# A change to a kernel

A Trainium2 kernel in raw Bass. Each change is traced through the code before it is run; then its result is given, and at the end why.

## The inputs

From the reference program:

~~~python
kernel_name = 'mk_xattn_ffn_d1_seqx_r8_8b2222'
~~~

The reference program's inputs, by name, type and shape:

~~~text
x: float32 [8, 128, 128]
ctx_1024: float32 [8, 120, 128]
L0_xattn_Wq: float32 [128, 128]
L0_xattn_bq: float32 [128]
L0_xattn_Wk: float32 [128, 128]
L0_xattn_bk: float32 [128]
L0_xattn_Wv: float32 [128, 128]
L0_xattn_bv: float32 [128]
L0_ffn_gate_w: float32 [8, 128]
L0_ffn_w1: float32 [8, 512, 128]
L0_ffn_w2: float32 [8, 128, 512]
L0_ffn_w3: float32 [8, 512, 128]
~~~

## The kernel

This version passes the check below.

~~~python
from contextlib import ExitStack
import concourse.bass as bass
from concourse import mybir
F32 = mybir.dt.float32
BF16 = mybir.dt.bfloat16
F16 = mybir.dt.float16
I32 = mybir.dt.int32
U32 = mybir.dt.uint32
ALU = mybir.AluOpType
ACT = mybir.ActivationFunctionType
AX = mybir.AxisListType
P = 128
def build(nc, x, ctxT, small, bv, w1T, w3T, w2T, out):
    B, S, D = x.shape
    C = ctxT.shape[1] // B
    E = small.shape[1] - 3 * D - 2
    H = w1T.shape[1] // E
    HC = H // P
    assert S == P and D == P and E == 8 and 4 * P <= 512 and H == 512
    G, TG = 2, B // 2
    TOK = B * S
    K2 = 2
    NPAIR = K2 * B
    NT = K2 * TOK // P + E + 2
    EPS = 1e-5
    SCALE = float(D) ** -0.5
    DR = D + K2
    tok_rows = nc.dram_tensor("tok_rows", [TOK, DR], F32, kind="Internal").ap()
    with ExitStack() as ctx:
        def sb(name, shape, dt=F32):
            return ctx.enter_context(nc.sbuf_tensor(name, shape, dt))
        def sem(name):
            return ctx.enter_context(nc.semaphore(name))
        bank = [ctx.enter_context(nc.psum_tensor(f"bank{i}", [P, 512], F32)) for i in range(8)]
        x_sb = sb("x_sb", [P, B, D])
        ctxT_sb = sb("ctxT_sb", [P, B, C])
        small_sb = sb("small_sb", [P, 3 * D + E + 2])
        wq_sb, wk_sb, wv_sb = (small_sb[:, c * D:(c + 1) * D] for c in range(3))
        gwT_sb = small_sb[:, 3 * D:3 * D + E]
        bq_sb = small_sb[:, 3 * D + E:3 * D + E + 1]
        bk_sb = small_sb[:, 3 * D + E + 1:3 * D + E + 2]
        bv_sb = sb("bv_sb", [P, D])
        w1_sb = sb("w1_sb", [P, E * H])
        w3_sb = sb("w3_sb", [P, E * H])
        w2_sb = sb("w2_sb", [P, E * H])
        ident = sb("ident", [P, P])
        before = sb("before", [P, P], BF16)
        ones = sb("ones", [P, P], BF16)
        iota_lane = sb("iota_lane", [P, P], BF16)
        iota_tile = sb("iota_tile", [P, NT], I32)
        iota_step = sb("iota_step", [P, E], I32)
        token_id = sb("token_id", [P, B])
        iota_raw = sb("iota_raw", [P, P + B + NT + 1], I32)
        iota_tilef = sb("iota_tilef", [P, NT])
        spare_row = sb("spare_row", [P, 1])
        minus_half = sb("minus_half", [P, B])
        zeros8 = sb("zeros8", [P, E])
        warm = sb("warm", [P, 1])
        stats = sb("stats", [P, 2, B, 6])
        meanvar = sb("meanvar", [P, 2, B, 2])
        vareps = sb("vareps", [P, 2, B])
        rstd = sb("rstd", [P, 2, B])
        xb = sb("xb", [P, B, D])
        xn = sb("xn", [P, B, D])
        xnT = sb("xnT", [P, B, P])
        qT = sb("qT", [P, B, P])
        kT = sb("kT", [P, B, C])
        v_sb = sb("v_sb", [C, B, D])
        smax = sb("smax", [P, B])
        nmax = sb("nmax", [P, B])
        probs = sb("probs", [P, B, C])
        psums = sb("psums", [P, B])
        rsum = sb("rsum", [P, B])
        pT = sb("pT", [C, B, P])
        x1 = sb("x1", [P, B, D])
        tok = sb("tok", [P, B, DR])
        x2n = tok[:, :, 0:D]
        x2nT = sb("x2nT", [P, B, P])
        gate = sb("gate", [P, B, E])
        top = sb("top", [P, B, 8])
        topi = sb("topi", [P, B, 8], U32)
        vdiff = sb("vdiff", [P, B])
        vexp = sb("vexp", [P, B])
        vden = sb("vden", [P, B])
        oh = sb("oh", [P, K2, B, E])
        member = sb("member", [P, B + 1, E], BF16)
        pick = sb("pick", [P, K2, B, E])
        rankf = sb("rankf", [P, K2, B])
        ranki = sb("ranki", [P, K2, B], I32)
        rtile = sb("rtile", [P, K2, B], I32)
        slane = sb("slane", [P, K2, B])
        lane_oh = sb("lane_oh", [P, K2, B, P], F16)
        over = sb("over", [P, E, E])
        ntile = sb("ntile", [P, E])
        tend = sb("tend", [P, E])
        tbase = sb("tbase", [P, E])
        pickt = sb("pickt", [P, K2, B, E])
        ptile = sb("ptile", [P, K2, B])
        stile = sb("stile", [P, K2, B])
        tile_oh = sb("tile_oh", [P, K2, B, 2, NT], F16)
        passed = sb("passed", [P, NT, E])
        expf = sb("expf", [P, NT])
        expc = sb("expc", [P, NT])
        pack2 = sb("pack2", [P, NT // 2])
        expert4 = sb("expert4", [P, NT // 2 - 1], I32)
        tcount = sb("tcount", [P, 1], I32)
        npairs_less3 = sb("npairs_less3", [P, 1], I32)
        slot_id = sb("slot_id", [P, NT])
        second_w = sb("second_w", [P, NT])
        first_w = sb("first_w", [P, NT])
        empty = sb("empty", [P, NT])
        spare = sb("spare", [P, NT])
        gather_id = sb("gather_id", [P, NT], U32)
        add_id = sb("add_id", [P, NT], U32)
        wpart = sb("wpart", [P, NT])
        slot_w = sb("slot_w", [P, NT])
        gid = [sb(f"gid{p}", [P, 1], U32) for p in range(2)]
        aid = [sb(f"aid{p}", [P, 1], U32) for p in range(2)]
        xg = [sb(f"xg{p}", [P, DR]) for p in range(2)]
        xgT = [sb(f"xgT{p}", [P, P]) for p in range(2)]
        sil = [sb(f"sil{p}", [P, H]) for p in range(2)]
        hid = [sb(f"hid{p}", [P, H]) for p in range(2)]
        hidT = [sb(f"hidT{p}", [P, H]) for p in range(2)]
        y_sb = [sb(f"y_sb{p}", [P, D]) for p in range(2)]
        ps_turn, ps_q, ps_k, ps_v, ps_s, ps_pT, ps_av, ps_rank = bank
        ps_gate = [ps_q, ps_k]
        ps_rank = [ps_pT, ps_rank]
        ps_fill = ps_v
        ps_xT, ps_y, ps_hT = bank[0], bank[3], bank[6]
        ps_a, ps_b = [bank[1], bank[2]], [bank[4], bank[5]]
        s_x = [sem(f"s_x_in{g}") for g in range(G)]
        s_small, s_bv = sem("s_small"), sem("s_bv")
        s_ctx = sem("s_ctx")
        s_w1, s_w3, s_w2 = sem("s_w1"), sem("s_w3"), sem("s_w2")
        s_raw = sem("s_raw")
        s_const = sem("s_const")
        s_ones, s_zero, s_warm = sem("s_ones"), sem("s_zero"), sem("s_warm")
        s_stat, s_mv, s_eps, s_rstd, s_xb = (sem(n) for n in ("s_stat", "s_mv", "s_eps", "s_rstd", "s_xb"))
        s_xn, s_x2n = sem("s_xn"), sem("s_x2n")
        s_turn, s_xnT = sem("s_turn"), sem("s_xnT")
        s_q, s_qT, s_k, s_kT, s_v, s_vsb = (sem(n) for n in ("s_q", "s_qT", "s_k", "s_kT", "s_v", "s_vsb"))
        s_score, s_smax, s_nmax, s_probs, s_rsum = (
            sem(n) for n in ("s_score", "s_smax", "s_nmax", "s_probs", "s_rsum"))
        s_pTp, s_pT, s_av, s_x1 = (sem(n) for n in ("s_pTp", "s_pT", "s_av", "s_x1"))
        s_turn2, s_x2nT, s_gate = sem("s_turn2"), sem("s_x2nT"), sem("s_gate")
        s_stored, s_rows = sem("s_stored"), sem("s_rows")
        s_vd, s_ve, s_pw = sem("s_vd"), sem("s_ve"), sem("s_pw")
        s_mem, s_rank, s_route = sem("s_mem"), sem("s_rank"), sem("s_route")
        s_slane, s_tile, s_fill, s_tab, s_ids, s_slot = (
            sem(n) for n in ("s_slane", "s_tile", "s_fill", "s_tab", "s_ids", "s_slot"))
        s_lane = [sem(f"s_lane{g}") for g in range(G)]
        s_ready = sem("s_ready")
        s_gid, s_aid, s_gat = sem("s_gid"), sem("s_aid"), [sem(f"s_gat{p}") for p in range(2)]
        s_xT, s_xgT, s_a, s_b, s_sil, s_hid, s_hT, s_hidT, s_y, s_ysb, s_add = (
            sem(n) for n in ("s_xT", "s_xgT", "s_a", "s_b", "s_sil", "s_hid", "s_hT", "s_hidT",
                             "s_y", "s_ysb", "s_add"))
        s_wpart, s_wsel = sem("s_wpart"), sem("s_wsel")
        def grp(t, g):
            return t[:, g * TG:(g + 1) * TG]
        def pairs_of(eng):
            eng.wait_ge(s_tab, 1)
            return eng.value_load(npairs_less3[0:1, 0:1], min_val=TOK * K2 // P // 2 - 3,
                                  max_val=(NT - 2) // 2 - 3) + 3
        CHOICES = (1, 0)
        def lanes_of(eng, g):
            for c in CHOICES:
                for t in range(g * TG, (g + 1) * TG):
                    eng.tensor_scalar(lane_oh[:, c, t, :], iota_lane[:, :], slane[:, c, t:t + 1], None,
                                      ALU.is_equal).then_inc(s_lane[g], 1)
        block = ctx.enter_context(nc.Block())
        @block.sync
        def _(sp):
            xv = x.rearrange("b s d -> s b d")
            cv = ctxT.rearrange("d (b c) -> d b c", b=B)
            sp.dma_start(grp(x_sb, 0), grp(xv, 0)).then_inc(s_x[0], 16)
            sp.dma_start(small_sb[:, :], small).then_inc(s_small, 16)
            sp.dma_start(ctxT_sb[:, :, :], cv).then_inc(s_ctx, 16)
            sp.dma_start(grp(x_sb, 1), grp(xv, 1)).then_inc(s_x[1], 16)
            sp.dma_start(bv_sb[:, :], bv.rearrange("(o d) -> o d", o=1).broadcast_to([P, D])).then_inc(s_bv, 16)
            half = E * H // 2
            for w_sb, w, s_w in ((w1_sb, w1T, s_w1), (w3_sb, w3T, s_w3), (w2_sb, w2T, s_w2)):
                for c in range(2):
                    sp.dma_start(w_sb[:, c * half:(c + 1) * half], w[:, c * half:(c + 1) * half]).then_inc(s_w, 16)
            rows = tok_rows.rearrange("(b s) d -> s b d", s=S)
            base_rows = out[0:TOK, :].rearrange("(b s) d -> s b d", s=S)
            for g in range(G):
                sp.wait_ge(s_x1, (g + 1) * TG)
                sp.dma_start(grp(base_rows, g), grp(x1, g)).then_inc(s_stored, 16)
            sp.dma_start(out[TOK:TOK + P, :], x1[:, 0, :]).then_inc(s_stored, 16)
            sp.wait_ge(s_x2n, B)
            sp.wait_ge(s_pw, 3)
            sp.dma_start(rows, tok[:, :, :]).then_inc(s_rows, 16)
            sp.wait_ge(s_stored, 48)
            sp.wait_ge(s_rows, 16)
        @block.gpsimd
        def _(pool):
            nc.gpsimd.memset(ident[:, :], 0.0).then_inc(s_raw, 1)
            nc.gpsimd.memset(before[:, :], 1.0).then_inc(s_raw, 1)
            nc.gpsimd.memset(minus_half[:, :], -0.5).then_inc(s_const, 1)
            pool.wait_ge(s_raw, 2)
            nc.gpsimd.affine_select(out=ident[:, :], in_=ident[:, :], compare_op=ALU.not_equal, fill=1.0,
                                    base=0, pattern=[[-1, P]], channel_multiplier=1).then_inc(s_const, 1)
            nc.gpsimd.affine_select(out=before[:, :], in_=before[:, :], compare_op=ALU.is_gt, fill=0.0,
                                    base=0, pattern=[[1, P]], channel_multiplier=-1).then_inc(s_const, 1)
            def rsqrt(n, g):
                k = n * G + g
                pool.wait_ge(s_const, 1)
                pool.wait_ge(s_eps, k + 1)
                nc.gpsimd.tensor_tensor(grp(rstd[:, n], g), grp(vareps[:, n], g), minus_half[:, 0:TG],
                                        ALU.pow).then_inc(s_rstd, 1)
            rsqrt(0, 0)
            for at, n, pattern, b, m in ((0, P, [[1, P]], 0, 0), (P, B, [[P, B]], P, 1),
                                         (P + B, NT, [[1, NT]], 0, 0), (P + B + NT, 1, [[0, 1]], TOK + P, 1)):
                nc.gpsimd.iota(iota_raw[:, at:at + n], pattern=pattern, base=b,
                               channel_multiplier=m).then_inc(s_raw, 1)
            for t, pattern, b, m in ((iota_tile, [[1, NT]], 0, 0), (iota_step, [[P, E]], 0, 0)):
                nc.gpsimd.iota(t[:, :], pattern=pattern, base=b, channel_multiplier=m).then_inc(s_const, 1)
            rsqrt(0, 1)
            pool.wait_ge(s_raw, 6)
            for t, at in ((iota_lane, 0), (token_id, P), (iota_tilef, P + B), (spare_row, P + B + NT)):
                nc.gpsimd.tensor_copy(t[:, :], iota_raw[:, at:at + t.shape[1]]).then_inc(s_const, 1)
            pool.wait_ge(s_bv, 16)
            for g in range(G):
                pool.wait_ge(s_x[g], 16)
                nc.gpsimd.tensor_tensor(grp(xb, g), grp(x_sb, g), bv_sb[:, :].unsqueeze(1).broadcast_to([P, TG, D]),
                                        ALU.add).then_inc(s_xb, 1)
            rsqrt(1, 0)
            rsqrt(1, 1)
            pool.wait_ge(s_slane, 1)
            lanes_of(nc.gpsimd, 0)
            def gather(p, ids):
                pool.wait_ge(s_rows, 16)
                nc.gpsimd.indirect_dma_start(
                    xg[p][:, :], None, tok_rows[:, :],
                    bass.IndirectOffsetOnAxis(ap=ids, axis=0)).then_inc(s_gat[p], 16)
            pool.wait_ge(s_ids, 1)
            for p in range(2):
                gather(p, gather_id[:, p:p + 1])
            def add_tile(i, p, free=True):
                pool.wait_ge(s_ids, 2)
                if free:
                    pool.wait_ge(s_add, 16 * i)
                nc.gpsimd.tensor_copy(aid[p][:, :], add_id[:, bass.ds(i, 1)]).then_inc(s_aid, 1)
                pool.wait_ge(s_ysb, i + 1)
                pool.wait_ge(s_aid, i + 1)
                pool.sem_inc(s_ready, 1)
                nc.gpsimd.indirect_dma_start(
                    out[:, :], bass.IndirectOffsetOnAxis(ap=aid[p][:, 0:1], axis=0), y_sb[p][:, :], None,
                    compute_op=ALU.add).then_inc(s_add, 16)
            def gather_next(i, p, gathers):
                pool.wait_ge(s_gat[p], gathers)
                nc.gpsimd.tensor_copy(gid[p][:, :], gather_id[:, bass.ds(i, 1)]).then_inc(s_gid, 1)
                pool.wait_ge(s_xT, i - 1)
                pool.wait_ge(s_wsel, i - 1)
                pool.wait_ge(s_gid, i - 1)
                pool.sem_inc(s_ready, 1)
                gather(p, gid[p][:, :])
            n = pairs_of(pool)
            gather_next(2, 0, 16)
            gather_next(3, 1, 16)
            pool.wait_ge(s_stored, 48)
            gather_next(4, 0, 32)
            add_tile(0, 0, False)
            with pool.Fori(1, n - 2) as j:
                gather_next(2 * j + 3, 1, 16 * j + 16)
                add_tile(2 * j - 1, 1)
                gather_next(2 * j + 4, 0, 16 * j + 32)
                add_tile(2 * j, 0)
            gather_next(2 * n - 1, 1, 16 * n - 16)
            add_tile(2 * n - 5, 1)
            add_tile(2 * n - 4, 0)
            add_tile(2 * n - 3, 1)
            add_tile(2 * n - 2, 0)
            add_tile(2 * n - 1, 1)
            pool.wait_ge(s_add, 32 * n)
        @block.scalar
        def _(act):
            def copy_kT(g):
                act.wait_ge(s_k, g + 1)
                nc.scalar.activation(grp(kT, g), ps_k[:, 0:TG * C], ACT.Identity,
                                     bias=bk_sb[:, 0:1]).then_inc(s_kT, 1)
            def copy_v(g):
                act.wait_ge(s_v, g + 1)
                nc.scalar.activation(grp(v_sb, g), ps_v[0:C, :], ACT.Copy).then_inc(s_vsb, 1)
            def copy_xnT(g):
                act.wait_ge(s_turn, g + 1)
                nc.scalar.activation(grp(xnT, g), ps_turn[:, :], ACT.Copy).then_inc(s_xnT, 1)
            def copy_qT(g):
                act.wait_ge(s_q, g + 1)
                nc.scalar.activation(grp(qT, g), ps_q[:, :], ACT.Identity,
                                     bias=bq_sb[:, 0:1]).then_inc(s_qT, 1)
            def softmax(g):
                act.wait_ge(s_nmax, g + 1)
                for t in range(g * TG, (g + 1) * TG):
                    k = t % TG
                    ins = nc.scalar.activation(probs[:, t, :], ps_s[:, k * C:(k + 1) * C], ACT.Exp,
                                               bias=nmax[:, t:t + 1], scale=SCALE,
                                               accum_out=psums[:, t:t + 1])
                    ins.then_inc(s_probs, 1)
            def copy_pT(g):
                act.wait_ge(s_pTp, g + 1)
                nc.scalar.activation(grp(pT, g), ps_pT[0:C, :], ACT.Copy).then_inc(s_pT, 1)
            def copy_x2nT(g):
                act.wait_ge(s_turn2, g + 1)
                nc.scalar.activation(grp(x2nT, g), ps_turn[:, :], ACT.Copy).then_inc(s_x2nT, 1)
            act.wait_ge(s_zero, 2)
            nc.scalar.activation(warm[:, :], zeros8[:, 0:1], ACT.Exp).then_inc(s_warm, 1)
            act.wait_ge(s_small, 16)
            copy_kT(0)
            copy_xnT(0)
            copy_kT(1)
            copy_qT(0)
            copy_v(0)
            copy_xnT(1)
            softmax(0)
            copy_pT(0)
            softmax(1)
            copy_pT(1)
            copy_x2nT(0)
            copy_x2nT(1)
            act.wait_ge(s_vd, 1)
            nc.scalar.activation(vexp[:, :], vdiff[:, :], ACT.Exp).then_inc(s_ve, 1)
            act.wait_ge(s_warm, 1)
            nc.scalar.activation(warm[:, :], zeros8[:, 0:1], ACT.Silu).then_inc(s_warm, 1)
            def silu(i, q, free):
                act.wait_ge(s_a, i + 1)
                if free:
                    act.wait_ge(s_hid, i - 1)
                nc.scalar.activation(sil[q][:, :], ps_a[q][:, :], ACT.Silu).then_inc(s_sil, 1)
            def copy_hidT(i, p, free):
                act.wait_ge(s_hT, i + 1)
                if free:
                    act.wait_ge(s_y, i - 1)
                nc.scalar.activation(hidT[p][:, :], ps_hT[:, :], ACT.Copy).then_inc(s_hidT, 1)
            n = pairs_of(act)
            silu(0, 0, False)
            copy_hidT(0, 0, False)
            silu(1, 1, False)
            copy_hidT(1, 1, False)
            silu(2, 0, True)
            with act.Fori(1, n - 1) as j:
                for p in range(2):
                    copy_hidT(2 * j + p, p, True)
                    silu(2 * j + p + 1, 1 - p, True)
            copy_hidT(2 * n - 2, 0, True)
            silu(2 * n - 1, 1, True)
            copy_hidT(2 * n - 1, 1, True)
        @block.vector
        def _(dve):
            dve_ = nc.vector
            dve_.memset(ones[:, :], 1.0).then_inc(s_ones, 1)
            dve_.memset(member[:, B, :], 0.0).then_inc(s_zero, 1)
            dve_.memset(zeros8[:, :], 0.0).then_inc(s_zero, 1)
            def norm_stats(n, g, src):
                k = n * G + g
                for t in range(g * TG, (g + 1) * TG):
                    if n:
                        dve.wait_ge(s_x1, t + 1)
                    ins = dve_.bn_stats(stats[:, n, t, :], src[:, t, :])
                ins.then_inc(s_stat, 1)
                dve.wait_ge(s_stat, k + 1)
                for t in range(g * TG, (g + 1) * TG):
                    ins = dve_.bn_aggr(meanvar[:, n, t, :], stats[:, n, t, :])
                ins.then_inc(s_mv, 1)
                dve.wait_ge(s_mv, k + 1)
                dve_.tensor_scalar(grp(vareps[:, n], g), grp(meanvar[:, n], g)[:, :, 1], EPS, None,
                                   ALU.add).then_inc(s_eps, 1)
            def normalise(n, g, src, dst, s_done):
                dve.wait_ge(s_rstd, n * G + g + 1)
                for t in range(g * TG, (g + 1) * TG):
                    dve_.tensor_scalar(dst[:, t, :], src[:, t, :], meanvar[:, n, t, 0:1],
                                       rstd[:, n, t:t + 1], ALU.subtract, ALU.mult).then_inc(s_done, 1)
            def row_max(g):
                dve.wait_ge(s_score, g + 1)
                dve_.tensor_reduce(grp(smax, g), ps_s[:, 0:TG * C].rearrange("p (t c) -> p t c", t=TG),
                                   AX.X, ALU.max).then_inc(s_smax, 1)
                dve.wait_ge(s_smax, g + 1)
                dve_.tensor_scalar(grp(nmax, g), grp(smax, g), -SCALE, None, ALU.mult).then_inc(s_nmax, 1)
            def row_sum(g):
                dve.wait_ge(s_probs, (g + 1) * TG)
                dve_.reciprocal(grp(rsum, g), grp(psums, g)).then_inc(s_rsum, 1)
            def residual(g):
                dve.wait_ge(s_rsum, g + 1)
                dve.wait_ge(s_av, g + 1)
                dve.wait_ge(s_xb, g + 1)
                for t in range(g * TG, (g + 1) * TG):
                    k = t % TG
                    ins = dve_.scalar_tensor_tensor(out=x1[:, t, :], in0=ps_av[:, k * D:(k + 1) * D],
                                                    scalar=rsum[:, t:t + 1], in1=xb[:, t, :],
                                                    op0=ALU.mult, op1=ALU.add)
                    ins.then_inc(s_x1, 1)
            route = [0]
            def link(ins):
                route[0] += 1
                ins.then_inc(s_route, 1)
                dve.wait_ge(s_route, route[0])
            def of(t, g):
                return t[:, :, g * TG:(g + 1) * TG]
            def top_two(g):
                dve.wait_ge(s_gate, g + 1)
                link(dve_.tensor_copy(grp(gate, g), ps_gate[g][:, 0:TG * E].rearrange("p (t e) -> p t e", t=TG)))
                for t in range(g * TG, (g + 1) * TG):
                    ins = dve_.max(top[:, t, :], gate[:, t, :])
                link(ins)
                for t in range(g * TG, (g + 1) * TG):
                    ins = dve_.max_index(topi[:, t, :], top[:, t, :], gate[:, t, :])
                link(ins)
                link(dve_.tensor_tensor(
                    of(oh, g), iota_tile[:, 0:E].unsqueeze(1).unsqueeze(1).broadcast_to([P, K2, TG, E]),
                    grp(topi, g)[:, :, 0:K2].rearrange("p t c -> p c t").unsqueeze(3).broadcast_to([P, K2, TG, E]),
                    ALU.is_equal))
                dve_.tensor_tensor(grp(member, g), grp(oh[:, 0], g), grp(oh[:, 1], g), ALU.add).then_inc(s_mem, 1)
            def ranks_of(g):
                dve.wait_ge(s_rank, g + 1)
                r = ps_rank[g][:, 0:TG * E].rearrange("p (t e) -> p t e", t=TG)
                for c in range(K2):
                    ins = dve_.tensor_tensor(grp(pick[:, c], g), r, grp(oh[:, c], g), ALU.mult)
                link(ins)
                link(dve_.tensor_reduce(of(rankf, g), of(pick, g), AX.X, ALU.add))
                link(dve_.tensor_copy(of(ranki, g), of(rankf, g)))
                link(dve_.tensor_scalar(of(rtile, g), of(ranki, g), 7, None, ALU.arith_shift_right))
                dve_.scalar_tensor_tensor(out=of(slane, g), in0=of(rtile, g), scalar=float(-P),
                                               in1=of(rankf, g), op0=ALU.mult, op1=ALU.add).then_inc(s_slane, 1)
            dve.wait_ge(s_x[0], 16)
            norm_stats(0, 0, x_sb)
            dve.wait_ge(s_x[1], 16)
            normalise(0, 0, x_sb, xn, s_xn)
            norm_stats(0, 1, x_sb)
            normalise(0, 1, x_sb, xn, s_xn)
            row_max(0)
            dve.wait_ge(s_q, 2)
            dve_.tensor_scalar(grp(qT, 1), ps_q[:, :].rearrange("p (t s) -> p t s", t=TG), bq_sb[:, 0:1], None,
                               ALU.add).then_inc(s_qT, 1)
            dve.wait_ge(s_v, 2)
            dve_.tensor_copy(grp(v_sb, 1), ps_v[0:C, :].rearrange("p (t d) -> p t d", t=TG)).then_inc(s_vsb, 1)
            row_max(1)
            row_sum(0)
            residual(0)
            norm_stats(1, 0, x1)
            row_sum(1)
            residual(1)
            normalise(1, 0, x1, x2n, s_x2n)
            norm_stats(1, 1, x1)
            dve.wait_ge(s_const, 9)
            top_two(0)
            normalise(1, 1, x1, x2n, s_x2n)
            ranks_of(0)
            top_two(1)
            dve_.tensor_tensor(vdiff[:, :], top[:, :, 1], top[:, :, 0], ALU.subtract).then_inc(s_vd, 1)
            dve.wait_ge(s_ve, 1)
            dve_.tensor_scalar(vden[:, :], vexp[:, :], 1.0, None, ALU.add).then_inc(s_pw, 1)
            dve.wait_ge(s_pw, 1)
            dve_.reciprocal(tok[:, :, D], vden[:, :]).then_inc(s_pw, 1)
            dve.wait_ge(s_pw, 2)
            dve_.tensor_tensor(tok[:, :, D + 1], vexp[:, :], tok[:, :, D], ALU.mult).then_inc(s_pw, 1)
            ranks_of(1)
            dve.wait_ge(s_slane, 2)
            count = ps_rank[1][:, TG * E:(TG + 1) * E]
            link(dve_.tensor_tensor(over[:, :, :], count.unsqueeze(2).broadcast_to([P, E, E]),
                                    iota_step[:, :].unsqueeze(1).broadcast_to([P, E, E]), ALU.is_gt))
            link(dve_.tensor_reduce(ntile[:, :], over[:, :, :], AX.X, ALU.add))
            link(dve_.tensor_tensor_scan(tend[:, :], ntile[:, :], zeros8[:, :], 0.0, ALU.add, ALU.add))
            link(dve_.tensor_tensor(tbase[:, :], tend[:, :], ntile[:, :], ALU.subtract))
            link(dve_.tensor_tensor(pickt[:, :, :, :].rearrange("p c t e -> p (c t) e"),
                                    oh[:, :, :, :].rearrange("p c t e -> p (c t) e"),
                                    tbase[:, :].unsqueeze(1).broadcast_to([P, NPAIR, E]), ALU.mult))
            link(dve_.tensor_reduce(ptile[:, :, :], pickt[:, :, :, :], AX.X, ALU.add))
            link(dve_.tensor_tensor(stile[:, :, :], ptile[:, :, :], rtile[:, :, :], ALU.add))
            for c in CHOICES:
                link(dve_.tensor_tensor(tile_oh[:, c, :, 1, :], iota_tilef[:, :].unsqueeze(1).broadcast_to([P, B, NT]),
                                        stile[:, c].unsqueeze(2).broadcast_to([P, B, NT]), ALU.is_equal))
                dve_.tensor_tensor(tile_oh[:, c, :, 0, :], tile_oh[:, c, :, 1, :],
                                   token_id[:, :].unsqueeze(2).broadcast_to([P, B, NT]),
                                   ALU.mult).then_inc(s_tile, 1)
            lanes_of(dve_, 1)
            dve.wait_ge(s_fill, 1)
            dve_.tensor_scalar(gather_id[:, :], ps_fill[:, 0:NT], float(-P), 0.0, ALU.add, ALU.max).then_inc(s_ids, 1)
            link(dve_.tensor_scalar(tcount[:, :], tend[:, E - 1:E], -5.0, None, ALU.add))
            dve_.tensor_scalar(npairs_less3[:, :], tcount[:, :], 1, None, ALU.arith_shift_right).then_inc(s_tab, 1)
            link(dve_.tensor_tensor(passed[:, :, :], tend[:, :].unsqueeze(1).broadcast_to([P, NT, E]),
                                    iota_tile[:, :].unsqueeze(2).broadcast_to([P, NT, E]), ALU.is_le))
            link(dve_.tensor_reduce(expf[:, :], passed[:, :, :], AX.X, ALU.add))
            link(dve_.tensor_scalar(expc[:, :], expf[:, :], float(E - 1), None, ALU.min))
            link(dve_.scalar_tensor_tensor(out=pack2[:, :], in0=expc[:, 1:NT:2], scalar=float(E),
                                           in1=expc[:, 0:NT:2], op0=ALU.mult, op1=ALU.add))
            dve_.scalar_tensor_tensor(out=expert4[:, :], in0=pack2[:, 1:NT // 2], scalar=float(E * E),
                                      in1=pack2[:, 0:NT // 2 - 1], op0=ALU.mult, op1=ALU.add).then_inc(s_tab, 1)
            dve_.tensor_copy(second_w[:, :], ps_fill[:, NT:2 * NT]).then_inc(s_slot, 1)
            link(dve_.tensor_scalar(empty[:, :], ps_fill[:, 0:NT], 0.0, None, ALU.is_equal))
            dve.wait_ge(s_slot, 1)
            dve_.tensor_scalar(first_w[:, :], second_w[:, :], -1.0, 1.0, ALU.mult, ALU.add).then_inc(s_slot, 1)
            link(dve_.tensor_scalar(spare[:, :], empty[:, :], spare_row[:, 0:1], None, ALU.mult))
            link(dve_.scalar_tensor_tensor(out=slot_id[:, :], in0=ps_fill[:, 0:NT], scalar=float(-P),
                                           in1=spare[:, :], op0=ALU.add, op1=ALU.add))
            dve_.tensor_copy(add_id[:, :], slot_id[:, :]).then_inc(s_ids, 1)
            dve.wait_ge(s_slot, 2)
            def copy_xT(i, p, free):
                dve.wait_ge(s_xT, i + 1)
                if free:
                    dve.wait_ge(s_b, i - 1)
                dve_.tensor_copy(xgT[p][:, :], ps_xT[:, 0:P]).then_inc(s_xgT, 1)
            def pick_weight(i, p):
                dve.wait_ge(s_xT, i + 1)
                dve_.tensor_scalar(wpart[:, bass.ds(i, 1)], second_w[:, bass.ds(i, 1)], xg[p][:, D + 1:D + 2], None,
                                   ALU.mult).then_inc(s_wpart, 1)
                dve.wait_ge(s_wpart, i + 1)
                dve_.scalar_tensor_tensor(out=slot_w[:, bass.ds(i, 1)], in0=first_w[:, bass.ds(i, 1)],
                                          scalar=xg[p][:, D:D + 1], in1=wpart[:, bass.ds(i, 1)],
                                          op0=ALU.mult, op1=ALU.add).then_inc(s_wsel, 1)
            def gate_mul(i, p, free):
                dve.wait_ge(s_sil, i + 1)
                dve.wait_ge(s_b, i + 1)
                if free:
                    dve.wait_ge(s_hT, i - 1)
                dve_.tensor_tensor(hid[p][:, :], ps_b[p][:, :], sil[p][:, :], ALU.mult).then_inc(s_hid, 1)
            def weigh(i, p, free):
                dve.wait_ge(s_y, i + 1)
                if free:
                    dve.wait_ge(s_add, 16 * i - 16)
                dve.wait_ge(s_wsel, i + 1)
                dve_.tensor_scalar(y_sb[p][:, :], ps_y[:, 0:D], slot_w[:, bass.ds(i, 1)], None,
                                   ALU.mult).then_inc(s_ysb, 1)
            n = pairs_of(dve)
            copy_xT(0, 0, False)
            pick_weight(0, 0)
            copy_xT(1, 1, False)
            pick_weight(1, 1)
            gate_mul(0, 0, False)
            copy_xT(2, 0, True)
            pick_weight(2, 0)
            gate_mul(1, 1, False)
            weigh(0, 0, False)
            copy_xT(3, 1, True)
            pick_weight(3, 1)
            gate_mul(2, 0, True)
            weigh(1, 1, False)
            with dve.Fori(1, n - 1) as j:
                for p in range(2):
                    i = 2 * j + p
                    copy_xT(i + 2, p, True)
                    pick_weight(i + 2, p)
                    gate_mul(i + 1, 1 - p, True)
                    weigh(i, p, True)
            gate_mul(2 * n - 1, 1, True)
            weigh(2 * n - 2, 0, True)
            weigh(2 * n - 1, 1, True)
        @block.tensor
        def _(pe):
            mm = nc.tensor.matmul
            def keys(g):
                if g:
                    pe.wait_ge(s_kT, g)
                mm(ps_k[:, 0:TG * C], wk_sb, grp(ctxT_sb, g), start=True, stop=True).then_inc(s_k, 1)
            def values(g):
                if g:
                    pe.wait_ge(s_vsb, g)
                for t in range(g * TG, (g + 1) * TG):
                    k = t % TG
                    last = mm(ps_v[0:C, k * D:(k + 1) * D], ctxT_sb[:, t, :], wv_sb, start=True, stop=True)
                last.then_inc(s_v, 1)
            def turn(g, src, s_src, s_free, s_done):
                if s_free is not None:
                    pe.wait_ge(*s_free)
                for t in range(g * TG, (g + 1) * TG):
                    k = t % TG
                    pe.wait_ge(s_src, t + 1)
                    last = nc.tensor.transpose(ps_turn[:, k * P:(k + 1) * P], src[:, t, :], ident[:, :])
                last.then_inc(s_done, 1)
            def queries(g):
                pe.wait_ge(s_xnT, g + 1)
                if g:
                    pe.wait_ge(s_qT, g)
                mm(ps_q[:, :], wq_sb, grp(xnT, g), start=True, stop=True).then_inc(s_q, 1)
            def scores(g):
                pe.wait_ge(s_qT, g + 1)
                pe.wait_ge(s_kT, g + 1)
                if g:
                    pe.wait_ge(s_probs, g * TG)
                for t in range(g * TG, (g + 1) * TG):
                    k = t % TG
                    last = mm(ps_s[:, k * C:(k + 1) * C], qT[:, t, :], kT[:, t, :], start=True, stop=True)
                last.then_inc(s_score, 1)
            def turn_probs(g):
                if g:
                    pe.wait_ge(s_pT, g)
                for t in range(g * TG, (g + 1) * TG):
                    k = t % TG
                    pe.wait_ge(s_probs, t + 1)
                    last = nc.tensor.transpose(ps_pT[0:C, k * P:(k + 1) * P], probs[:, t, :], ident[:, :])
                last.then_inc(s_pTp, 1)
            def attend(g):
                pe.wait_ge(s_pT, g + 1)
                pe.wait_ge(s_vsb, g + 1)
                if g:
                    pe.wait_ge(s_x1, g * TG)
                for t in range(g * TG, (g + 1) * TG):
                    k = t % TG
                    last = mm(ps_av[:, k * D:(k + 1) * D], pT[:, t, :], v_sb[:, t, :], start=True, stop=True)
                last.then_inc(s_av, 1)
            def gates(g):
                pe.wait_ge(s_x2nT, g + 1)
                for t in range(g * TG, (g + 1) * TG):
                    k = t % TG
                    last = mm(ps_gate[g][:, k * E:(k + 1) * E], x2nT[:, t, :], gwT_sb, start=True, stop=True)
                last.then_inc(s_gate, 1)
            def count_before(g):
                pe.wait_ge(s_mem, g + 1)
                nb, lo = TG + g, g * TG
                tiles = TG * G if g else TG - 1
                r = ps_rank[g][:, 0:nb * E].rearrange("p (b e) -> p b e", b=nb)
                mm(r, before[:, :], member[:, lo:lo + nb, :], start=True, stop=False)
                for t in range(tiles):
                    later = max(t + 1 - lo, 0)
                    last = mm(r[:, later:, :], ones[:, :],
                              member[:, t, :].unsqueeze(1).broadcast_to([P, nb - later, E]),
                              start=False, stop=(t == tiles - 1))
                last.then_inc(s_rank, 1)
            def keep_busy(bank, n):
                for _ in range(n):
                    mm(bank[:, :], ones[:, :], ones[:, :].unsqueeze(1).broadcast_to([P, 4, P]),
                       start=True, stop=True)
            pe.wait_ge(s_ones, 1)
            keep_busy(ps_rank[1], 10)
            pe.wait_ge(s_const, 3)
            pe.wait_ge(s_small, 16)
            pe.wait_ge(s_ctx, 16)
            keys(0)
            turn(0, xn, s_xn, None, s_turn)
            keys(1)
            queries(0)
            values(0)
            turn(1, xn, s_xn, (s_xnT, 1), s_turn)
            scores(0)
            queries(1)
            values(1)
            turn_probs(0)
            scores(1)
            attend(0)
            keep_busy(ps_rank[1], 2)
            turn_probs(1)
            attend(1)
            keep_busy(ps_rank[1], 6)
            turn(0, x2n, s_x2n, (s_xnT, 2), s_turn2)
            gates(0)
            keep_busy(ps_rank[1], 8)
            turn(1, x2n, s_x2n, (s_x2nT, 1), s_turn2)
            pe.wait_ge(s_zero, 1)
            pe.wait_ge(s_pT, 2)
            count_before(0)
            gates(1)
            keep_busy(ps_rank[1], 4)
            count_before(1)
            keep_busy(ps_av, 10)
            pe.wait_ge(s_vsb, 2)
            order = [(c, g * TG + k) for g in range(G) for c in CHOICES for k in range(TG)]
            for k, (c, t) in enumerate(order):
                pe.wait_ge(s_tile, CHOICES.index(c) + 1)
                pe.wait_ge(s_lane[k // TG // K2], k % (TG * K2) + 1)
                mine = (1 + c) * NT
                last = mm(ps_fill[:, 0:mine], lane_oh[:, c, t, :],
                          tile_oh[:, c, t, 0:1 + c].rearrange("p a t -> p (a t)"),
                          start=(k == 0), stop=(k == NPAIR - 1))
            last.then_inc(s_fill, 1)
            keep_busy(ps_av, 6)
            def turn_tokens(i, gathers, p, free=True):
                pe.wait_ge(s_gat[p], gathers)
                if free:
                    pe.wait_ge(s_xgT, i)
                nc.tensor.transpose(ps_xT[:, 0:P], xg[p][:, 0:D], ident[:, :]).then_inc(s_xT, 1)
            def first(i, e, p, free):
                pe.wait_ge(s_xgT, i + 1)
                if free:
                    pe.wait_ge(s_sil, i - 1)
                mm(ps_a[p][:, :], xgT[p][:, :], w1_sb[:, bass.ds(e * H, H)], start=True, stop=True)\
                    .then_inc(s_a, 1)
            def second(i, e, p, free):
                if free:
                    pe.wait_ge(s_hid, i - 1)
                mm(ps_b[p][:, :], xgT[p][:, :], w3_sb[:, bass.ds(e * H, H)], start=True, stop=True)\
                    .then_inc(s_b, 1)
            def turn_hidden(i, p, free=True):
                pe.wait_ge(s_hid, i + 1)
                if free:
                    pe.wait_ge(s_hidT, i)
                for c in range(HC):
                    last = nc.tensor.transpose(ps_hT[:, c * P:(c + 1) * P], hid[p][:, c * P:(c + 1) * P], ident[:, :])
                last.then_inc(s_hT, 1)
            def third(i, e, p, free=True):
                pe.wait_ge(s_hidT, i + 1)
                if free:
                    pe.wait_ge(s_ysb, i)
                for c in range(HC):
                    last = mm(ps_y[:, 0:D], hidT[p][:, c * P:(c + 1) * P], w2_sb[:, bass.ds(e * H + c * D, D)],
                              start=(c == 0), stop=(c == HC - 1))
                last.then_inc(s_y, 1)
            def experts_of(j):
                w = pe.value_load(expert4[0:1, bass.ds(j, 1)], min_val=0, max_val=E ** 4 - 1)
                return [w % E, (w // E) % E, (w // E ** 2) % E, w // E ** 3]
            def pair(j, e, free=True, gathered=True):
                for p in range(2):
                    i = 2 * j + p
                    third(i, e[p], p, free or p)
                    first(i + 2, e[p + 2], p, True)
                    turn_hidden(i + 1, 1 - p)
                    if gathered or p == 0:
                        turn_tokens(i + 3, 16 * (j + 2 + p), 1 - p)
                    second(i + 2, e[p + 2], p, True)
            n = pairs_of(pe)
            pe.wait_ge(s_w1, 32)
            pe.wait_ge(s_w3, 32)
            pe.wait_ge(s_w2, 32)
            pe.wait_ge(s_tab, 2)
            e = experts_of(0)
            turn_tokens(0, 16, 0, False)
            first(0, e[0], 0, False)
            turn_tokens(1, 16, 1)
            second(0, e[0], 0, False)
            first(1, e[1], 1, False)
            turn_hidden(0, 0, False)
            turn_tokens(2, 32, 0)
            second(1, e[1], 1, False)
            pair(0, e, free=False)
            with pe.Fori(1, n - 2) as j:
                pair(j, experts_of(j))
            e = experts_of(n - 2)
            pair(n - 2, e, gathered=False)
            third(2 * n - 2, e[2], 0)
            turn_hidden(2 * n - 1, 1)
            third(2 * n - 1, e[3], 1)
def kernel(**inputs):
    import numpy as np
    import concourse.bacc as bacc
    from concourse.bass_utils import run_bass_kernel_spmd
    E, H, D = inputs["L0_ffn_w1"].shape
    P = 128
    arrays = {
        "x": inputs["x"],
        "ctxT": np.transpose(inputs["ctx_1024"], (2, 0, 1)).reshape(D, -1),
        "small": np.concatenate([inputs["L0_xattn_Wq"], inputs["L0_xattn_Wk"], inputs["L0_xattn_Wv"],
                                 np.transpose(inputs["L0_ffn_gate_w"]),
                                 inputs["L0_xattn_bq"][:, None], inputs["L0_xattn_bk"][:, None]], axis=1),
        "bv": inputs["L0_xattn_bv"],
        "w1T": np.transpose(inputs["L0_ffn_w1"], (2, 0, 1)).reshape(D, E * H),
        "w3T": np.transpose(inputs["L0_ffn_w3"], (2, 0, 1)).reshape(D, E * H),
        "w2T": np.transpose(np.reshape(inputs["L0_ffn_w2"], (E, D, H // P, P)), (3, 0, 2, 1)).reshape(P, E * H),
    }
    nc = bacc.Bacc("TRN2", target_bir_lowering=False, num_devices=1)
    feeds, args = {}, []
    for name, a in arrays.items():
        a = np.ascontiguousarray(a)
        feeds[f"in_{name}"] = a
        args.append(nc.dram_tensor(f"in_{name}", a.shape, mybir.dt.from_np(a.dtype), kind="ExternalInput").ap())
    tokens = inputs["x"].shape[0] * inputs["x"].shape[1]
    res = nc.dram_tensor("out_rows", (tokens + P, D), F32, kind="ExternalOutput").ap()
    build(nc, *args, res)
    r = run_bass_kernel_spmd(nc, [feeds], core_ids=[0])
    return r.results[0]["out_rows"][:tokens].reshape(inputs["x"].shape)
~~~

## The check

Each version is built for the chip and then run in the instruction-level simulator with its race detector on. The run must end, and the outputs must be finite and agree with the reference within bounds. A version can fail by a data race, a semaphore race, a deadlock, NaN or inf, wrong values, a read of memory that it has not written, or a refusal by the build. The simulator fills memory that was never written with NaN and refuses most reads of bytes that still belong to an earlier tile.

## Change 1, to the kernel above

~~~diff
--- before.py
+++ after.py
@@ -76,7 +76,6 @@
         tok = sb("tok", [P, B, DR])
         x2n = tok[:, :, 0:D]
         x2nT = sb("x2nT", [P, B, P])
-        gate = sb("gate", [P, B, E])
         top = sb("top", [P, B, 8])
         topi = sb("topi", [P, B, 8], U32)
         vdiff = sb("vdiff", [P, B])
@@ -85,8 +84,7 @@
         oh = sb("oh", [P, K2, B, E])
         member = sb("member", [P, B + 1, E], BF16)
         pick = sb("pick", [P, K2, B, E])
-        rankf = sb("rankf", [P, K2, B])
-        ranki = sb("ranki", [P, K2, B], I32)
+        rank = sb("rank", [P, K2, B], I32)
         rtile = sb("rtile", [P, K2, B], I32)
         slane = sb("slane", [P, K2, B])
         lane_oh = sb("lane_oh", [P, K2, B, P], F16)
@@ -125,6 +123,7 @@
         ps_turn, ps_q, ps_k, ps_v, ps_s, ps_pT, ps_av, ps_rank = bank
         ps_gate = [ps_q, ps_k]
         ps_rank = [ps_pT, ps_rank]
+        ps_x2n = [ps_turn, ps_v]
         ps_fill = ps_v
         ps_xT, ps_y, ps_hT = bank[0], bank[3], bank[6]
         ps_a, ps_b = [bank[1], bank[2]], [bank[4], bank[5]]
@@ -148,7 +147,7 @@
         s_mem, s_rank, s_route = sem("s_mem"), sem("s_rank"), sem("s_route")
         s_slane, s_tile, s_fill, s_tab, s_ids, s_slot = (
             sem(n) for n in ("s_slane", "s_tile", "s_fill", "s_tab", "s_ids", "s_slot"))
-        s_lane = [sem(f"s_lane{g}") for g in range(G)]
+        s_lane_pool, s_lane_dve = sem("s_lane_pool"), sem("s_lane_dve")
         s_ready = sem("s_ready")
         s_gid, s_aid, s_gat = sem("s_gid"), sem("s_aid"), [sem(f"s_gat{p}") for p in range(2)]
         s_xT, s_xgT, s_a, s_b, s_sil, s_hid, s_hT, s_hidT, s_y, s_ysb, s_add = (
@@ -162,11 +161,12 @@
             return eng.value_load(npairs_less3[0:1, 0:1], min_val=TOK * K2 // P // 2 - 3,
                                   max_val=(NT - 2) // 2 - 3) + 3
         CHOICES = (1, 0)
-        def lanes_of(eng, g):
-            for c in CHOICES:
-                for t in range(g * TG, (g + 1) * TG):
-                    eng.tensor_scalar(lane_oh[:, c, t, :], iota_lane[:, :], slane[:, c, t:t + 1], None,
-                                      ALU.is_equal).then_inc(s_lane[g], 1)
+        fills = [[(c, g * TG + k) for c in CHOICES for k in range(TG)] for g in range(G)]
+        NPOOL = 5
+        def lane_one_hots(eng, pairs, s_done):
+            for c, t in pairs:
+                eng.tensor_scalar(lane_oh[:, c, t, :], iota_lane[:, :], slane[:, c, t:t + 1], None,
+                                  ALU.is_equal).then_inc(s_done, 1)
         block = ctx.enter_context(nc.Block())
         @block.sync
         def _(sp):
@@ -227,7 +227,9 @@
             rsqrt(1, 0)
             rsqrt(1, 1)
             pool.wait_ge(s_slane, 1)
-            lanes_of(nc.gpsimd, 0)
+            lane_one_hots(nc.gpsimd, fills[0], s_lane_pool)
+            pool.wait_ge(s_slane, 2)
+            lane_one_hots(nc.gpsimd, fills[1][:NPOOL], s_lane_pool)
             def gather(p, ids):
                 pool.wait_ge(s_rows, 16)
                 nc.gpsimd.indirect_dma_start(
@@ -301,8 +303,11 @@
                 act.wait_ge(s_pTp, g + 1)
                 nc.scalar.activation(grp(pT, g), ps_pT[0:C, :], ACT.Copy).then_inc(s_pT, 1)
             def copy_x2nT(g):
-                act.wait_ge(s_turn2, g + 1)
-                nc.scalar.activation(grp(x2nT, g), ps_turn[:, :], ACT.Copy).then_inc(s_x2nT, 1)
+                for h in range(2):
+                    act.wait_ge(s_turn2, 2 * g + h + 1)
+                    t, w = g * TG + h * TG // 2, TG // 2
+                    nc.scalar.activation(x2nT[:, t:t + w], ps_x2n[h][:, 0:w * P],
+                                         ACT.Copy).then_inc(s_x2nT, 1)
             act.wait_ge(s_zero, 2)
             nc.scalar.activation(warm[:, :], zeros8[:, 0:1], ACT.Exp).then_inc(s_warm, 1)
             act.wait_ge(s_small, 16)
@@ -390,37 +395,40 @@
                                                     op0=ALU.mult, op1=ALU.add)
                     ins.then_inc(s_x1, 1)
             route = [0]
-            def link(ins):
+            def link(ins, besides=0):
                 route[0] += 1
                 ins.then_inc(s_route, 1)
-                dve.wait_ge(s_route, route[0])
+                dve.wait_ge(s_route, route[0] - besides)
             def of(t, g):
                 return t[:, :, g * TG:(g + 1) * TG]
             def top_two(g):
+                def gate(t):
+                    return ps_gate[g][:, t % TG * E:(t % TG + 1) * E]
                 dve.wait_ge(s_gate, g + 1)
-                link(dve_.tensor_copy(grp(gate, g), ps_gate[g][:, 0:TG * E].rearrange("p (t e) -> p t e", t=TG)))
-                for t in range(g * TG, (g + 1) * TG):
-                    ins = dve_.max(top[:, t, :], gate[:, t, :])
+                for t in range(g * TG, (g + 1) * TG):
+                    ins = dve_.max(top[:, t, :], gate(t))
                 link(ins)
                 for t in range(g * TG, (g + 1) * TG):
-                    ins = dve_.max_index(topi[:, t, :], top[:, t, :], gate[:, t, :])
+                    ins = dve_.max_index(topi[:, t, :], top[:, t, :], gate(t))
                 link(ins)
                 link(dve_.tensor_tensor(
                     of(oh, g), iota_tile[:, 0:E].unsqueeze(1).unsqueeze(1).broadcast_to([P, K2, TG, E]),
                     grp(topi, g)[:, :, 0:K2].rearrange("p t c -> p c t").unsqueeze(3).broadcast_to([P, K2, TG, E]),
                     ALU.is_equal))
                 dve_.tensor_tensor(grp(member, g), grp(oh[:, 0], g), grp(oh[:, 1], g), ALU.add).then_inc(s_mem, 1)
-            def ranks_of(g):
-                dve.wait_ge(s_rank, g + 1)
+            def own_counts(g):
                 r = ps_rank[g][:, 0:TG * E].rearrange("p (t e) -> p t e", t=TG)
                 for c in range(K2):
                     ins = dve_.tensor_tensor(grp(pick[:, c], g), r, grp(oh[:, c], g), ALU.mult)
-                link(ins)
-                link(dve_.tensor_reduce(of(rankf, g), of(pick, g), AX.X, ALU.add))
-                link(dve_.tensor_copy(of(ranki, g), of(rankf, g)))
-                link(dve_.tensor_scalar(of(rtile, g), of(ranki, g), 7, None, ALU.arith_shift_right))
-                dve_.scalar_tensor_tensor(out=of(slane, g), in0=of(rtile, g), scalar=float(-P),
-                                               in1=of(rankf, g), op0=ALU.mult, op1=ALU.add).then_inc(s_slane, 1)
+                return ins
+            def rank_of(g):
+                with nc.allow_low_precision("whole numbers below 2048"):
+                    return dve_.tensor_reduce(of(rank, g), of(pick, g), AX.X, ALU.add)
+            def rank_tile(g):
+                return dve_.tensor_scalar(of(rtile, g), of(rank, g), 7, None, ALU.arith_shift_right)
+            def rank_lane(g):
+                return dve_.scalar_tensor_tensor(out=of(slane, g), in0=of(rtile, g), scalar=float(-P),
+                                                 in1=of(rank, g), op0=ALU.mult, op1=ALU.add)
             dve.wait_ge(s_x[0], 16)
             norm_stats(0, 0, x_sb)
             dve.wait_ge(s_x[1], 16)
@@ -444,7 +452,11 @@
             dve.wait_ge(s_const, 9)
             top_two(0)
             normalise(1, 1, x1, x2n, s_x2n)
-            ranks_of(0)
+            dve.wait_ge(s_rank, 1)
+            link(own_counts(0))
+            link(rank_of(0))
+            link(rank_tile(0))
+            rank_lane(0).then_inc(s_slane, 1)
             top_two(1)
             dve_.tensor_tensor(vdiff[:, :], top[:, :, 1], top[:, :, 0], ALU.subtract).then_inc(s_vd, 1)
             dve.wait_ge(s_ve, 1)
@@ -453,13 +465,17 @@
             dve_.reciprocal(tok[:, :, D], vden[:, :]).then_inc(s_pw, 1)
             dve.wait_ge(s_pw, 2)
             dve_.tensor_tensor(tok[:, :, D + 1], vexp[:, :], tok[:, :, D], ALU.mult).then_inc(s_pw, 1)
-            ranks_of(1)
-            dve.wait_ge(s_slane, 2)
+            dve.wait_ge(s_rank, 2)
             count = ps_rank[1][:, TG * E:(TG + 1) * E]
+            link(own_counts(1))
             link(dve_.tensor_tensor(over[:, :, :], count.unsqueeze(2).broadcast_to([P, E, E]),
-                                    iota_step[:, :].unsqueeze(1).broadcast_to([P, E, E]), ALU.is_gt))
-            link(dve_.tensor_reduce(ntile[:, :], over[:, :, :], AX.X, ALU.add))
-            link(dve_.tensor_tensor_scan(tend[:, :], ntile[:, :], zeros8[:, :], 0.0, ALU.add, ALU.add))
+                                    iota_step[:, :].unsqueeze(1).broadcast_to([P, E, E]), ALU.is_gt), besides=1)
+            link(rank_of(1), besides=1)
+            link(dve_.tensor_reduce(ntile[:, :], over[:, :, :], AX.X, ALU.add), besides=1)
+            link(rank_tile(1), besides=1)
+            link(dve_.tensor_tensor_scan(tend[:, :], ntile[:, :], zeros8[:, :], 0.0, ALU.add, ALU.add), besides=1)
+            rank_lane(1).then_inc(s_slane, 1)
+            dve.wait_ge(s_route, route[0])
             link(dve_.tensor_tensor(tbase[:, :], tend[:, :], ntile[:, :], ALU.subtract))
             link(dve_.tensor_tensor(pickt[:, :, :, :].rearrange("p c t e -> p (c t) e"),
                                     oh[:, :, :, :].rearrange("p c t e -> p (c t) e"),
@@ -472,11 +488,12 @@
                 dve_.tensor_tensor(tile_oh[:, c, :, 0, :], tile_oh[:, c, :, 1, :],
                                    token_id[:, :].unsqueeze(2).broadcast_to([P, B, NT]),
                                    ALU.mult).then_inc(s_tile, 1)
-            lanes_of(dve_, 1)
+            dve.wait_ge(s_slane, 2)
+            lane_one_hots(dve_, fills[1][NPOOL:], s_lane_dve)
+            link(dve_.tensor_scalar(tcount[:, :], tend[:, E - 1:E], -5.0, None, ALU.add))
+            dve_.tensor_scalar(npairs_less3[:, :], tcount[:, :], 1, None, ALU.arith_shift_right).then_inc(s_tab, 1)
             dve.wait_ge(s_fill, 1)
             dve_.tensor_scalar(gather_id[:, :], ps_fill[:, 0:NT], float(-P), 0.0, ALU.add, ALU.max).then_inc(s_ids, 1)
-            link(dve_.tensor_scalar(tcount[:, :], tend[:, E - 1:E], -5.0, None, ALU.add))
-            dve_.tensor_scalar(npairs_less3[:, :], tcount[:, :], 1, None, ALU.arith_shift_right).then_inc(s_tab, 1)
             link(dve_.tensor_tensor(passed[:, :, :], tend[:, :].unsqueeze(1).broadcast_to([P, NT, E]),
                                     iota_tile[:, :].unsqueeze(2).broadcast_to([P, NT, E]), ALU.is_le))
             link(dve_.tensor_reduce(expf[:, :], passed[:, :, :], AX.X, ALU.add))
@@ -566,6 +583,17 @@
                     pe.wait_ge(s_src, t + 1)
                     last = nc.tensor.transpose(ps_turn[:, k * P:(k + 1) * P], src[:, t, :], ident[:, :])
                 last.then_inc(s_done, 1)
+            def turn_x2n(g):
+                for h in range(2):
+                    if g:
+                        pe.wait_ge(s_x2nT, h + 1)
+                    else:
+                        pe.wait_ge(*((s_xnT, 2), (s_vsb, 2))[h])
+                    for k in range(TG // 2):
+                        t = g * TG + h * TG // 2 + k
+                        pe.wait_ge(s_x2n, t + 1)
+                        last = nc.tensor.transpose(ps_x2n[h][:, k * P:(k + 1) * P], x2n[:, t, :], ident[:, :])
+                    last.then_inc(s_turn2, 1)
             def queries(g):
                 pe.wait_ge(s_xnT, g + 1)
                 if g:
@@ -598,9 +626,9 @@
                     last = mm(ps_av[:, k * D:(k + 1) * D], pT[:, t, :], v_sb[:, t, :], start=True, stop=True)
                 last.then_inc(s_av, 1)
             def gates(g):
-                pe.wait_ge(s_x2nT, g + 1)
                 for t in range(g * TG, (g + 1) * TG):
                     k = t % TG
+                    pe.wait_ge(s_x2nT, 2 * g + k * 2 // TG + 1)
                     last = mm(ps_gate[g][:, k * E:(k + 1) * E], x2nT[:, t, :], gwT_sb, start=True, stop=True)
                 last.then_inc(s_gate, 1)
             def count_before(g):
@@ -640,10 +668,10 @@
             turn_probs(1)
             attend(1)
             keep_busy(ps_rank[1], 6)
-            turn(0, x2n, s_x2n, (s_xnT, 2), s_turn2)
+            turn_x2n(0)
             gates(0)
             keep_busy(ps_rank[1], 8)
-            turn(1, x2n, s_x2n, (s_x2nT, 1), s_turn2)
+            turn_x2n(1)
             pe.wait_ge(s_zero, 1)
             pe.wait_ge(s_pT, 2)
             count_before(0)
@@ -652,10 +680,13 @@
             count_before(1)
             keep_busy(ps_av, 10)
             pe.wait_ge(s_vsb, 2)
-            order = [(c, g * TG + k) for g in range(G) for c in CHOICES for k in range(TG)]
+            order = fills[0] + fills[1]
             for k, (c, t) in enumerate(order):
                 pe.wait_ge(s_tile, CHOICES.index(c) + 1)
-                pe.wait_ge(s_lane[k // TG // K2], k % (TG * K2) + 1)
+                if k < len(fills[0]) + NPOOL:
+                    pe.wait_ge(s_lane_pool, k + 1)
+                else:
+                    pe.wait_ge(s_lane_dve, k + 1 - len(fills[0]) - NPOOL)
                 mine = (1 + c) * NT
                 last = mm(ps_fill[:, 0:mine], lane_oh[:, c, t, :],
                           tile_oh[:, c, t, 0:1 + c].rearrange("p a t -> p (a t)"),
~~~

### Trace

1. The diff, hunk by hunk.
- `gate` removed; `rankf` and `ranki` replaced by one I32 `rank`.
- `ps_x2n = [ps_turn, ps_v]`, banks 0 and 3; bank 3 is also `ps_fill`.
- `s_lane[g]` becomes `s_lane_pool` and `s_lane_dve`.
- `fills`, `NPOOL = 5` and `lane_one_hots` replace `lanes_of`.
- GpSimd also builds the first five one-hots of group 1, behind `s_slane >= 2`.
- `copy_x2nT` copies two halves, one from each bank.
- `link` gains `besides`; `top_two` reads PSUM directly; `ranks_of` splits into four helpers.
- VectorE order: the group 1 rank chain is interleaved with the tile-count chain; `tcount` and `npairs_less3` move ahead of `s_fill`.
- TensorE: `turn_x2n`, per-half waits in `gates`, new lane waits in the fill loop.

2. Sizes. `ps_v[0:C, :]` fills `grp(v_sb, g)`, so TG·D = 512, TG = 4, B = 8, NPAIR = 16, NT = 26. Each `fills[g]` holds 8 pairs.

3. Bank 0 in `turn_x2n`. At g=0, h=0 the wait `(s_xnT, 2)` covers both `copy_xnT` reads. t = 0, 1 go to columns 0:128 and 128:256 behind `s_x2n >= 1, 2`, and `s_turn2` reaches 1. ScalarE waits `2*g+h+1 = 1` and copies `x2nT[:, 0:2]` from columns 0:256; shapes agree at 256 elements. At g=1, h=0 TensorE waits `s_x2nT >= 1`, the copy that read bank 0. t = 4, 5; `s_turn2` reaches 3 and ScalarE waits 3.

4. Bank 3 in `turn_x2n`. At g=0, h=1 the wait is `(s_vsb, 2)`. Two engines increment `s_vsb` once each, so only both reads give 2. t = 2, 3, `s_turn2` reaches 2. At g=1, h=1 the wait `s_x2nT >= 2` covers the ScalarE read of bank 3; t = 6, 7, `s_turn2` reaches 4. TensorE writes one bank while ScalarE reads the other, so no bank is shared at once.

5. `gates`: `2*g + k*2//TG + 1` gives 1, 1, 2, 2 for g=0 and 3, 3, 4, 4 for g=1. These match the copies of t = 0-1, 2-3, 4-5, 6-7. Can the fill matmuls write bank 3 while ScalarE still reads the last half? `gates(1)` waits `s_x2nT >= 4` earlier in TensorE's stream, which closes it. The transposes leave written-bits in bank 3. Fill k=0 has c=1, `start=True` and writes all 2·NT = 52 columns on 128 partitions, so later matmuls add to fresh data.

6. `max` and `max_index` on PSUM. `gate(t)` is columns `(t%4)*8` to `+8`, written by `gates(g)` and guarded by `dve.wait_ge(s_gate, g + 1)`. The Trainium skill, PSUM — Partial Sum Buffer, allows VectorE one tensor input from PSUM; each instruction has one, since `top` is in SBUF. The later read matters for the next writers of banks 1 and 2, `first(0)` and `first(1)`. They follow `count_before(1)`, which waits `s_mem >= 2`. That increment comes after the link on the last `max_index`. Meanwhile `gates(1)` writes bank 2 while `top_two(0)` reads bank 1.

7. `rank_of`. It reduces fp32 `pick` into I32 under `allow_low_precision`, which answers the builder's accumulation check. Each sum has one non-zero whole number below 1024, so the conversion is exact. `rank_lane` takes two I32 SBUF inputs, converted to fp32, and gives `rank - 128*rtile`. Group 0: `s_rank >= 1` is restored by hand, then full links order pick → rank → rtile → slane.

8. The `besides` chain. Let r be the route count before it. The Trainium skill, VectorE: DVE Perf Modes, warns that a same-engine read after write needs a semaphore, so every pair is checked.
- `own_counts(1)` is r+1, wait r+1.
- `over` is r+2, wait r+1; it reads `count`, covered by `s_rank >= 2`.
- `rank_of(1)` reads `pick` (r+1, waited); it is r+3, wait r+2.
- `ntile` reads `over` (r+2, waited); it is r+4, wait r+3.
- `rank_tile(1)` reads `rank` (r+3, waited); it is r+5, wait r+4.
- `tend` reads `ntile` (r+4, waited); it is r+6, wait r+5.
- `rank_lane(1)` reads `rtile` (r+5) and `rank` (r+3), both waited.
- `dve.wait_ge(s_route, route[0])` waits r+6 before `tbase` reads `tend`.

Can different increments meet the wait for r+2 while r+2 and r+3 are both outstanding? All increments come from VectorE, whose queue is strict FIFO, so value r+2 names the `over` instruction. The same shape occurs in `s_x1`, incremented four times in a row.

9. The removed `dve.wait_ge(s_slane, 2)` after the ranks. It guarded VectorE's reads of `slane`; it now stands just before `lane_one_hots(dve_, ...)`. `stile` reads `rtile` of both groups, covered by r+5 and the group 0 link. `pickt` reads `oh`, linked in `top_two`.

10. Lane one-hots. GpSimd reads `slane[:, c, 0..3]` after `s_slane >= 1`, then (1,4), (1,5), (1,6), (1,7), (0,4) after `s_slane >= 2`; `s_lane_pool` runs 1 to 13. VectorE writes (0,5), (0,6), (0,7); `s_lane_dve` runs 1 to 3. The slices of `lane_oh` are disjoint. TensorE at k=0 waits pool 1, at k=8 pool 9 for (1,4), at k=12 pool 13 for (0,4). At k=13 it waits dve `14-8-5 = 1` for (0,5), at k=15 dve 3. GpSimd reads `iota_lane`, its own earlier write. `s_slane` comes after `dve.wait_ge(s_const, 9)`, and 1+2+2+4 = 9 includes that copy.

11. Deadlock? GpSimd's wait for `s_slane >= 2` needs `s_rank >= 2` and `s_ve`. Those need `rsqrt(1, 1)`, issued earlier on GpSimd, and TensorE work ahead of the fill. ScalarE runs `copy_x2nT(0)`, `copy_x2nT(1)`, then waits `s_vd`; `turn_x2n(1)` needs `s_x2n >= 8`, which VectorE raises before waiting on `s_rank >= 1`. `count_before(0)` follows `turn_x2n(1)`, whose waits of 1 and 2 are met by group 0 copies. No cycle forms.

12. `s_tab` reaches 1 earlier, before `s_fill`. What did that wait also imply for each reader?
- TensorE issues the fill first and waits `s_tab >= 2`.
- GpSimd waits `s_ids >= 1` before `pairs_of`.
- ScalarE's `silu(0)` waits `s_a`, which follows `s_tab >= 2`.
- `tcount` reads `tend`, already waited, and is linked to the shift.
- `gather_id` loses the link behind it. `gather_next` reads it after GpSimd's `s_ids >= 1`. The next VectorE instructions touch other buffers.
- The two `s_tab` and two `s_ids` increments keep their order.

13. Weighing. No step found an unordered access, a miscounted wait or a changed value. The riskiest new access is the fill writing bank 3 after the new ScalarE reads, closed by `pe.wait_ge(s_x2nT, 2 * g + k * 2 // TG + 1)` reaching 4. Next is `rank_lane(1)`, closed by the wait for r+5. A residual risk is a build refusal of `max_index` on PSUM or of the I32 reduce; the printed lines show neither as illegal. The version is expected to pass.

Verdict before the run: it passes the check (chance of passing: 80 in 100).

### Result

The version passed the check.

## Why change 1 passed

A near version failed with a data race:

~~~text
PsumBankConflict: PSUM bank conflict (core 0): Activation READ(bank0) and the earlier PE WRITE(bank0) both use PSUM bank 0, partitions 0-31, and nothing orders them: the earlier instruction is PE instruction #65 and engine Activation is only synchronized with PE instructions through #64.
Prior Instruction I-984 :  PE Matmult wait:S[s_x2n]>=3 out=[dt.float32@bank0_set+256:[[512, 128], [1, 128]]] in=[dt.float32@ident_set:[[128, 128], [1, 128]], dt.float32@tok_set+260:[[1040, 128], [1, 128]]] start_tensor_calc=True stop_tensor_calc=True is_transpose=True tile_size=(128, 128) tile_position=(0, 0) 
[cut]
~~~

From that version to this one (the hunks that bear on the fault; one other is left out):

~~~diff
--- before.py
+++ after.py
@@ -124,4 +124,5 @@
         ps_gate = [ps_q, ps_k]
         ps_rank = [ps_pT, ps_rank]
+        ps_x2n = [ps_turn, ps_v]
         ps_fill = ps_v
         ps_xT, ps_y, ps_hT = bank[0], bank[3], bank[6]
@@ -306,5 +307,5 @@
                     act.wait_ge(s_turn2, 2 * g + h + 1)
                     t, w = g * TG + h * TG // 2, TG // 2
-                    nc.scalar.activation(x2nT[:, t:t + w], ps_turn[:, h * w * P:(h + 1) * w * P],
+                    nc.scalar.activation(x2nT[:, t:t + w], ps_x2n[h][:, 0:w * P],
                                          ACT.Copy).then_inc(s_x2nT, 1)
             act.wait_ge(s_zero, 2)
@@ -581,7 +582,17 @@
                     k = t % TG
                     pe.wait_ge(s_src, t + 1)
-                    ins = nc.tensor.transpose(ps_turn[:, k * P:(k + 1) * P], src[:, t, :], ident[:, :])
-                    if (k + 1) % (TG // parts) == 0:
-                        ins.then_inc(s_done, 1)
+                    last = nc.tensor.transpose(ps_turn[:, k * P:(k + 1) * P], src[:, t, :], ident[:, :])
+                last.then_inc(s_done, 1)
+            def turn_x2n(g):
+                for h in range(2):
+                    if g:
+                        pe.wait_ge(s_x2nT, h + 1)
+                    else:
+                        pe.wait_ge(*((s_xnT, 2), (s_vsb, 2))[h])
+                    for k in range(TG // 2):
+                        t = g * TG + h * TG // 2 + k
+                        pe.wait_ge(s_x2n, t + 1)
+                        last = nc.tensor.transpose(ps_x2n[h][:, k * P:(k + 1) * P], x2n[:, t, :], ident[:, :])
+                    last.then_inc(s_turn2, 1)
             def queries(g):
                 pe.wait_ge(s_xnT, g + 1)
@@ -658,8 +669,8 @@
             attend(1)
             keep_busy(ps_rank[1], 6)
-            turn(0, x2n, s_x2n, (s_xnT, 2), s_turn2, parts=2)
+            turn_x2n(0)
             gates(0)
             keep_busy(ps_rank[1], 8)
-            turn(1, x2n, s_x2n, (s_x2nT, 2), s_turn2, parts=2)
+            turn_x2n(1)
             pe.wait_ge(s_zero, 1)
             pe.wait_ge(s_pT, 2)
~~~

The most fragile place is the half-by-half handoff of the `x2n` transposes. ScalarE starts copying after two of a group's four transposes, while TensorE goes on with the other two.

The deciding rule comes from the Trainium skill, PSUM — Partial Sum Buffer: two engines on one bank × quadrant collide even at disjoint columns. The message agrees with it.

The near version kept both halves in bank 0: `parts=2` raised `s_turn2` after k=1, and ScalarE read `ps_turn[:, h * w * P:(h + 1) * w * P]`. The message names the transpose waiting on `s_x2n>=3`, with input `tok_set+260` (t=2, 2·130) and output `bank0_set+256`. That is PE instruction #65, and ScalarE was synchronized only through #64. The read is likely the h=0 copy of columns 0:256.

`ps_x2n = [ps_turn, ps_v]` sends t=2, 3 to bank 3, so that copy reads a bank TensorE has left. The waits in `turn_x2n` guard reuse: `(s_xnT, 2)` and `(s_vsb, 2)` at g=0, then `pe.wait_ge(s_x2nT, h + 1)` at g=1. The original kernel also used bank 0 for all four transposes, but `last.then_inc(s_done, 1)` fired only after the fourth. Chip behaviour: not run.

The trace in hindsight. Steps 3 and 4 decided it: each half has its own bank, with a wait before reuse. Step 13 ranked the fill's write to bank 3 as riskiest and omitted this split, where the near version failed.

Step 6 is false in "`gates(1)` writes bank 2 while `top_two(0)` reads bank 1". `gates(1)` follows `count_before(0)`, which waits `s_mem >= 1`, raised at the end of `top_two(0)`, so the two do not overlap. Step 12's "`gather_id` loses the link behind it" is also inexact: the `tcount` link moved ahead, but the link on `passed` now follows `gather_id` directly. The verdict is unaffected.

Step 8 partly leaned on `s_x1` in the passing code. The result settles that the build accepts `max_index` on PSUM and the I32 reduce, and that the race detector accepts the `besides=1` waits.

To carry over. When a PSUM handoff is split so that the reader starts after part of the writes, check that the remaining TensorE writes go to another bank or quadrant, or wait for the reader, since disjoint columns of one bank × quadrant still collide. Then check that the added bank's earlier readers and next writer are each ordered by a wait.
